# A change to a kernel

A Trainium2 kernel in raw Bass. Each change is traced through the code before it is run; then its result is given, and at the end why.

## The inputs

The reference program's inputs, by name, type and shape:

~~~text
L0_attn_x: float32 [2, 2048, 256]
L0_attn_f_in_w: float32 [1160, 256]
L0_attn_f_conv_w: float32 [640, 4]
L0_attn_f_conv_b: float32 [640]
L0_attn_f_dt_bias: float32 [8]
L0_attn_f_A_log: float32 [8]
L0_attn_f_Dp: float32 [8]
L0_attn_f_norm_w: float32 [512]
L0_attn_f_out_w: float32 [256, 512]
L0_attn_b_in_w: float32 [1160, 256]
L0_attn_b_conv_w: float32 [640, 4]
L0_attn_b_conv_b: float32 [640]
L0_attn_b_dt_bias: float32 [8]
L0_attn_b_A_log: float32 [8]
L0_attn_b_Dp: float32 [8]
L0_attn_b_norm_w: float32 [512]
L0_attn_b_out_w: float32 [256, 512]
L0_ffn_q_w: float32 [256, 256]
L0_ffn_k_w: float32 [256, 256]
L0_ffn_v_w: float32 [256, 256]
L0_ffn_out_w: float32 [256, 256]
L0_ffn_gate_w: float32 [256, 256]
L0_ffn_gate_b: float32 [256]
L0_ffn_scale_w: float32 [16, 16]
L0_ffn_n1_g: float32 [256]
L0_ffn_n1_b: float32 [256]
L0_ffn_n2_g: float32 [256]
L0_ffn_n2_b: float32 [256]
L0_ffn_moe_gate_w: float32 [256, 8]
L0_ffn_moe_gate_b: float32 [8]
L0_ffn_w1: float32 [8, 256, 512]
L0_ffn_b1: float32 [8, 512]
L0_ffn_ln_g: float32 [8, 512]
L0_ffn_ln_b: float32 [8, 512]
L0_ffn_w2: float32 [8, 512, 256]
L0_ffn_b2: float32 [8, 256]
L0_ffn_res_scale: float32 [8]
~~~

## The kernel

This version passes the check below. Parts that the changes do not touch are left out, as marked.

~~~python
from contextlib import ExitStack
import concourse.bass as bass
from concourse import mybir
from concourse.alu_op_type import AluOpType as ALU
F32 = mybir.dt.float32
BF16 = mybir.dt.bfloat16
U32 = mybir.dt.uint32
ACT = mybir.ActivationFunctionType
AX_X = mybir.AxisListType.X
P = 128
BATCH, SEQ, D = 2, 2048, 256
TOK = BATCH * SEQ
NCH = TOK // P
KD = D // P
BLK = 512
CPB = BLK // P
NBLK = TOK // BLK
BPS = SEQ // BLK
DI, NST, NH, HP = 512, 64, 8, 64
CI = DI // P
CX = (DI + 2 * NST) // P
TAPS = 4
EPS = 1e-5
AH, HD = 16, 16
NE, FF = 8, 512
FT = FF // P
class Signal:
    def __init__(self, sem, events, by):
        self.sem, self.events, self.by, self.raised = sem, list(events), by, 0
        self.value = {e: by * (i + 1) for i, e in enumerate(self.events)}
    def up(self, *event):
        e = event[0] if len(event) == 1 else event
        assert self.events[self.raised] == e, (self.events[self.raised], e)
        self.raised += 1
        return self.sem, self.by
    def at(self, *event):
        return self.sem, self.value[event[0] if len(event) == 1 else event]
    def all(self):
        return self.at(*self.events[-1]) if isinstance(self.events[-1], tuple) else self.at(self.events[-1])
# ... lines 40 to 42 left out
    def up(self):
        self.n += 1
        return self.sem, 1
    def last(self, back=0):
        return self.sem, self.n - back
class Sems:
    def __init__(self, nc):
        self.nc, self.raised = nc, []
    def engine(self, name):
        self.raised.append(self.nc.alloc_semaphore(name))
        return self.raised[-1]
    def events(self, name, events):
        return Signal(self.engine(name), events, 1)
    def own(self, name):
        return Own(self.engine(name))
    def dma(self, name, events):
        return Signal(self.nc.alloc_semaphore(name), events, 16)
# ... lines 60 to 63 left out
def heads(ap, n, w):
    return ap.rearrange("p (h q) -> p h q", h=n, q=w)
def over_last(ap, w):
    return ap.unsqueeze(2).to_broadcast([ap.shape[0], ap.shape[1], w])
def over_mid(ap, n):
    return ap.unsqueeze(1).to_broadcast([ap.shape[0], n, ap.shape[1]])
# ... lines 70 to 88 left out
def norm_and_steps(nc, sems, ctx, K, io, xnT, sp, cum_dram, w_in, chan, loaded):
    def sb(name, shape, dt=F32):
        return ctx.enter_context(nc.sbuf_tensor(name, shape, dt))
    def ps(name, shape, dt=F32):
        return ctx.enter_context(nc.psum_tensor(name, shape, dt))
# ... lines 94 to 106 left out
    cum = sp["cum"]
# ... lines 108 to 111 left out
    flip = ps("flip_psum", [P, NCH * NH])
    cump = ps("cum_psum", [P, 2, NCH * NH])
# ... lines 114 to 117 left out
    order = list(lagged((("stats", 0), ("turn", 1), ("steps", 2)), NBLK))
    turns = [(b, k) for b in range(NBLK) for k in range(KD)]
    x_load = [sems.dma(f"x_load{b}", [0]) for b in range(NBLK)]
    const_load = sems.dma("const_load", [0])
# ... lines 122 to 130 left out
    own = sems.own("stage1_vector")
    with nc.Block() as block:
        @block.sync
        def _(sp_):
            for b in range(NBLK):
                c = slice(b * CPB, (b + 1) * CPB)
                nc.sync.dma_start(x[:, c, :], xv[:, c, :]).then_inc(*x_load[b].up(0))
            for d in range(2):
                nc.sync.dma_start(chan[d][:, :], io[f"chan{d}"]).then_inc(*loaded["chan"].up(d))
            nc.sync.dma_start(w_in[:, :, :], io["w_in0"]).then_inc(*loaded["w_in"].up(0))
            sp_.wait_ge(*dve_steps.at("cum_t"))
            nc.sync.dma_start(cum_dram.rearrange("(a p) t -> p a t", p=P),
# ... lines 143 to 149 stand in the diff
            for b, k in turns:
                act.wait_ge(*turned.at(b, k))
                nc.scalar.copy(xnT[:, k, b * BLK:(b + 1) * BLK], tbank[(b * KD + k) % 3][:, :]).then_inc(*x_t.up(b, k))
            act.wait_ge(*dve_steps.at("softplus_in"))
            nc.scalar.activation(tmp[:, :, :], tmp[:, :, :], ACT.Exp).then_inc(*act_steps.up("exp"))
# ... lines 155 to 189 left out
            nc.tensor.matmul(flip[:, :], K["flip"], tmp[:, 1, :], start=True, stop=True).then_inc(*pe_steps.up("flip"))
            pe.wait_ge(*dve_steps.at("da"))
            nc.tensor.matmul(flat(cump), K["upto"], flat(da), start=True, stop=True).then_inc(*pe_steps.up("cum"))
            nc.tensor.matmul(flat(totp), K["ones"], flat(da), start=True, stop=True).then_inc(*pe_steps.up("tot"))
# ... lines 194 to 196 left out
                    t = nc.tensor.transpose(cum_t[:, d, k, :], cum[:, d, k * P:(k + 1) * P], K["ident"])
            t.then_inc(*pe_steps.up("cum_t"))
        @block.vector
        def _(ve):
# ... lines 201 to 219 left out
            bias = [dt_bias[:, d * NH:(d + 1) * NH].unsqueeze(1).to_broadcast([P, NCH, NH]) for d in range(2)]
# ... lines 221 to 236 left out
            nc.vector.scalar_tensor_tensor(sp["dt"][:, :, :], raw[:, :, :], 0.0, lg[:, :, :],
                                           ALU.max, ALU.add).then_inc(*own.up())
            ve.wait_ge(*own.last())
            for d in range(2):
                v = nc.vector.tensor_tensor(g3(da, d), g3(sp["dt"], d),
                                            neg_a[:, d * NH:(d + 1) * NH].unsqueeze(1).to_broadcast([P, NCH, NH]),
                                            ALU.mult)
# ... lines 244 to 250 stand in the diff
                                    ALU.subtract).then_inc(*dve_steps.up("rest"))
            ve.wait_ge(*pe_steps.at("cum_t"))
            nc.vector.tensor_copy(cumT[:, :, :, :], cum_t[:, :, :, :]).then_inc(*dve_steps.up("cum_t"))
        @block.gpsimd
        def _(po):
# ... lines 256 to 258 left out
BLOCKS = [(d, b, j) for d in range(2) for b in range(BATCH) for j in range(BPS)]
NB = len(BLOCKS)
NQ = NB * CPB
TILES_AT = [4, 0, 5], [1, 2, 6], [3, 7], [8]
def mamba_order():
# ... lines 264 to 266 left out
    for q in range(NQ):
        n, j = divmod(q, CPB)
        last, more, follows = j == CPB - 1, n + 1 < NB, q + 1 < NQ
# ... lines 270 to 288 left out
        if follows and last:
            yield "products", n + 1, q + 1
    yield "project_out", NB - 1, NQ - 1
def starts(q):
    return q % CPB == 0 and BLOCKS[q // CPB][2] == 0
def block_at(n):
    d, b, j = BLOCKS[n]
    return b * BPS + (j if d == 0 else BPS - 1 - j)
def chunk_at(q):
    n, j = divmod(q, CPB)
    return block_at(n) * CPB + (j if BLOCKS[n][0] == 0 else CPB - 1 - j)
def span(a, width, backward):
    if not backward:
        return slice(a, a + width)
    return slice(a + width - 1, a - 1 if a else None, -1)
def mamba(nc, sems, ctx, K, io, to_dram, cum_dram, xnT, sp, w_in, chan, loaded, acc):
    def sb(name, shape, dt=F32):
        return ctx.enter_context(nc.sbuf_tensor(name, shape, dt))
    def ps(name, shape, dt=F32):
        return ctx.enter_context(nc.psum_tensor(name, shape, dt))
    w_out = [sb(f"w_out{d}", [P, CI, D]) for d in range(2)]
    pre = sb("conv_in", [P, CX, TAPS - 1 + BLK])
    xs = sb("x_conv", [P, 2, CI, BLK])
    bc = sb("bc_conv", [P, BLK])
# ... lines 313 to 325 stand in the diff
    ce = sb("c_decayed", [P, 2, BLK])
    S = sb("state", [P, 2, DI // 2])
    ms = sb("mean_square", [P, 2])
    rrms = sb("rrms", [P, 2])
    rot = [ps(f"rot{i}", [P, BLK]) for i in range(3)]
    gb = ps("gb_psum", [P, BLK])
    xt = ps("xt_psum", [P, BLK])
    up = ps("state_psum", [P, BLK])
    yp = [ps(f"y_psum{i}", [P, BLK]) for i in range(2)]
# ... lines 335 to 341 stand in the diff
    chunks = lambda what: [q for _, q in of(what)]
    tiles = of("project")
    users = []
    for what, n, x in order:
# ... lines 346 to 352 stand in the diff
    def scan_of(what, d, q):
        g, n = chunk_at(q), NH // 2 if what == "etot" else NH
        return sp[what][:, d, g * n:(g + 1) * n]
# ... lines 356 to 367 stand in the diff
    c_spread = sems.events("c_decay_ready", [q for q in chunks("decays_to") if not starts(q)])
    m_exp = sems.events("decay_ready", chunks("decays"))
    bc_ready = sems.events("bc_ready", [n for n, _ in of("silu_x")])
    x_ready = sems.events("x_ready", [n for n, _ in of("silu_x")])
    z_ready = sems.events("z_ready", [n for n, _ in of("silu_z")])
    acc_act = sems.events("rows_stored", [q for q in range(NQ) if BLOCKS[q // CPB][0] == 0])
    scaled = sems.events("w_out_scaled", range(2))
    conv = sems.events("convolved", [(n, c) for n, c in tiles if c < CX])
    halo = sems.events("halo_ready", [(0, c) for c in range(CX)] + [(n + 1, c) for n, c in tiles
                                                                         if c < CX and n + 1 < NB])
    z_dve = sems.events("z_stored_vector", [(n, c) for n, c in tiles if c == CX + CI - 1])
    x_dt = sems.events("x_dt_ready", chunks("products"))
# ... lines 380 to 404 stand in the diff
            for d in range(2):
                nc.sync.dma_start(w_out[d][:, :, :], io[f"w_out{d}"]).then_inc(*w_out_load[d].up(0))
            sp_.wait_ge(*loaded["zeros"].at(0))
            for k in range(KD):
                nc.sync.dma_start(to_dram.rearrange("(t p) (k c) -> p t k c", p=P, k=KD)[:, :, k, :],
                                  over_mid(K["zeros"], TILES)).then_inc(*loaded["zero_rows"].up(k))
# ... lines 411 to 425 stand in the diff
                d, sl, ch = BLOCKS[n][0], n % 2, slice(x % CPB * P, (x % CPB + 1) * P)
                q, two = x, x % 2
                if what == "project":
                    c, user = x, ("tile", n, x)
                    if (n, c) == tiles[0]:
                        pe.wait_ge(*loaded["w_in"].at(0))
                    if n == NB // 2 and c == TILES_AT[0][0]:
                        pe.wait_ge(*w_in_load.at(0))
                    if user in before:
                        pe.wait_ge(*bank_read(before[user]))
                    col = DI + c * P if c < CX else (c - CX) * P
                    for k in range(KD):
                        m = nc.tensor.matmul(bank[user][:, :], w_in[:, k, col:col + P],
                                             xnT[:, k, span(block_at(n) * BLK, BLK, d)], start=(k == 0),
                                             stop=(k == KD - 1))
                    m.then_inc(*projected.up(n, c))
                if what == "products":
# ... lines 443 to 449 stand in the diff
                    for c in range(CI):
                        t = nc.tensor.transpose(xt[:, c * P:(c + 1) * P], xs[:, sl, c, ch], K["ident"])
                    t.then_inc(*products_x.up(q))
# ... lines 453 to 459 stand in the diff
                                             xdt[:, two, h * HP:(h + 1) * HP], M[:, two, h * P:(h + 1) * P],
                                             start=(h < 2), stop=starts(q), skip_group_check=True)
                    if not starts(q):
                        pe.wait_ge(*c_ready.at(q))
                        pe.wait_ge(*s_ready.at(q - 1))
                        for h in range(NH):
                            o, j = halves[h % 2], h // 2
                            m = nc.tensor.matmul(yp[two][o, j * P:(j + 1) * P], S[o, 1 - two, j * HP:(j + 1) * HP],
                                                 ce[o, two, j * P:(j + 1) * P], start=False, stop=True,
                                                 skip_group_check=True)
                    m.then_inc(*y_summed.up(q))
                    pe.wait_ge(*b_ready.at(q))
                    pe.wait_ge(*x_w.at(q))
                    for r in range(2):
                        m = nc.tensor.matmul(up[halves[r], 0:DI // 2], btok[:, two, :],
                                             xw[:, two, :].rearrange("p (j r c) -> p j r c", r=2, c=HP)[:, :, r, :],
                                             start=True, stop=True, skip_group_check=True)
# ... lines 477 to 491 stand in the diff
            for what, n, x in order:
                d, sl, q, two = BLOCKS[n][0], n % 2, x, x % 2
# ... lines 494 to 507 stand in the diff
                    if n >= 2 and x == CX:
                        act.wait_ge(*gated.at((n - 1) * CPB - 1))
                    nc.scalar.copy(zs[:, sl, x - CX, :], bank["tile", n, x][:, :]).then_inc(*z_act.up(n, x))
                if what == "silu_x":
                    act.wait_ge(*conv.at(n, CI))
# ... lines 513 to 517 left out
                    nc.scalar.activation(CT[0:NST, sl, :], bc[NST:P, :], ACT.Silu)
                    nc.scalar.activation(CT[NST:P, sl, :], bc[NST:P, :], ACT.Silu).then_inc(*bc_ready.up(n))
                    act.wait_ge(*conv.at(n, CI - 1))
                    nc.scalar.activation(xs[:, sl, :, :], xs[:, sl, :, :], ACT.Silu).then_inc(*x_ready.up(n))
                if what == "silu_z":
# ... lines 523 to 544 stand in the diff
                    nc.scalar.mul(acc[:, chunk_at(q), :], bank["rows", q][:, 0:D],
                                  rrms[:, two:two + 1]).then_inc(*acc_act.up(q))
# ... lines 547 to 552 stand in the diff
                    v = nc.vector.tensor_scalar_mul(w_out[d][:, c, :], w_out[d][:, c, :], nw(d, c))
                v.then_inc(*scaled.up(d))
            for c in range(CX):
                nc.vector.memset(pre[:, c, 0:TAPS - 1], 0.0).then_inc(*halo.up(0, c))
            for what, n, x in order:
                d, sl, ch = BLOCKS[n][0], n % 2, slice(x % CPB * P, (x % CPB + 1) * P)
# ... lines 559 to 572 stand in the diff
                            h = nc.vector.tensor_copy(pre[:, c, 0:TAPS - 1], pre[:, c, BLK:])
                        else:
                            h = nc.vector.memset(pre[:, c, 0:TAPS - 1], 0.0)
                        h.then_inc(*halo.up(n + 1, c))
                if what == "project" and x == CX + CI - 1:
# ... lines 578 to 588 stand in the diff
                        ve.wait_ge(*x_w.at(q - 2))
# ... lines 590 to 603 stand in the diff
                        v = nc.vector.tensor_copy(S[:, two, :], up[:, 0:DI // 2])
                    else:
                        ve.wait_ge(*s_decayed.at(q))
# ... lines 607 to 628 stand in the diff
                        ve.wait_ge(*rooted.at(q))
                        g = chunk_at(q)
                        nc.vector.scalar_tensor_tensor(acc[:, g, :], bank["rows", q][:, 0:D], rrms[:, two:two + 1],
                                                       acc[:, g, :], ALU.mult, ALU.add).then_inc(*acc_dve.up(q))
        @block.gpsimd
        def _(po):
            for what, n, x in order:
                d, sl, ch = BLOCKS[n][0], n % 2, slice(x % CPB * P, (x % CPB + 1) * P)
                q, two = x, x % 2
                if what == "products":
# ... lines 639 to 641 left out
                    nc.gpsimd.tensor_tensor(heads(xw[:, two, :], NH, HP), heads(xdt[:, two, :], NH, HP),
                                            over_last(scan_of("eto", d, q), HP), ALU.mult).then_inc(*x_w.up(q))
                    if not starts(q):
                        po.wait_ge(*c_spread.at(q))
# ... lines 646 to 657 stand in the diff
                        po.wait_ge(*y_summed.at(q - 1))
                        nc.gpsimd.tensor_tensor(heads(S[:, two, :], NH // 2, HP), heads(S[:, 1 - two, :], NH // 2, HP),
                                                over_last(scan_of("etot", d, q), HP),
# ... lines 661 to 667 stand in the diff
                    nc.gpsimd.tensor_tensor(sq[:, two, 0:2, :], sq[:, two, 0:2, :], sq[:, two, 2:4, :],
                                            ALU.add).then_inc(*pool_own.up())
                    po.wait_ge(*pool_own.last())
                    nc.gpsimd.tensor_tensor(sq[:, two, 0, :], sq[:, two, 0, :], sq[:, two, 1, :],
                                            ALU.add).then_inc(*squared.up(q))
                if what == "project_out":
                    po.wait_ge(*mean_read.at(q))
# ... lines 675 to 684 left out
HG = 4
# ... lines 686 to 689 left out
GROUPS = [(b, g) for b in range(BATCH) for g in range(NG)]
# ... lines 691 to 694 left out
class Stacks:
    def __init__(self, nc, sems, scope, srcT):
        def sb(name, shape, dt=F32):
            return scope.enter_context(nc.sbuf_tensor(name, shape, dt))[:]
# ... lines 699 to 706 left out
        self.ones = sb("ones_row", [MROWS, P], BF16)
        self.qk_dram = nc.dram_tensor("qk_rows", (2, P, 3, SEQ), BF16, kind="Internal").ap()
        blocks = [(n, s) for n in range(len(GROUPS)) for s in range(SB)]
        halves = [(n, j) for n in range(len(GROUPS)) for j in range(2)]
        self.loaded = sems.dma("w_qk_load", range(2))
        self.one = sems.events("ones_row_ready", [0])
        self.ones_in = sems.dma("ones_fill", [0])
        self.projected = sems.events("qk_projected", blocks)
# ... lines 715 to 749 left out
        for s, x, _, q in S.blocks(j):
# ... lines 751 to 767 left out
        for s, x, p, _ in S.blocks(j):
# ... lines 769 to 772 left out
        for s, x, p, _ in S.blocks(j):
# ... lines 774 to 784 left out
    (_, x0, _, q0), (_, x1, _, q1) = S.blocks(j)
# ... lines 786 to 795 left out
        for s, x, p, _ in S.blocks(j):
# ... lines 797 to 799 left out
        for s, x, p, _ in S.blocks(j):
# ... lines 801 to 804 left out
    for s, _, p, q in S.blocks(j):
# ... lines 806 to 809 left out
        for kind, row, of in (("q", 0, q), ("k", w, k)):
            nc.sync.dma_start(S.qk_dram[n % 2, row:row + w, :, s * BLK:(s + 1) * BLK],
                              p[of, :, :]).then_inc(*S.saved[s].up(n, kind))
def stack_on_sync(nc, sp_, S, n, t, scored):
# ... lines 814 to 819 left out
    for kind, dst, base, part in (("q", S.qs, 0, Q_TERMS[t]), ("k", S.ks, HG * HD, K_TERMS[t])):
        rows = S.qk_dram[slot, base:base + HG * HD, part, :].rearrange("(h r) c -> r h c", h=HG)
        nc.sync.dma_start(dst[t * HD:(t + 1) * HD, slot, :, :], rows).then_inc(*S.stacked[slot].up(n, t, kind))
def residual_and_values(nc, sems, ctx, K, io, mixed, srcT, S, V, src_mv, src_rstd, x1_dram, x1_saved):
    def sb(name, shape, dt=F32):
        return ctx.enter_context(nc.sbuf_tensor(name, shape, dt))
    def ps(name, shape, dt=F32):
        return ctx.enter_context(nc.psum_tensor(name, shape, dt))
# ... lines 828 to 841 left out
    order = []
# ... lines 843 to 852 left out
    users = [(what, n, j, i) for what, n, j, i in order if what in ("project", "scale")]
    bank = {u: sbank[i % 2] for i, u in enumerate(users)}
    before = {u: users[i - 2] for i, u in enumerate(users) if i >= 2}
    def bank_read(u):
        what, n, j, i = u
        return S.raw_in.at(n, 2 * j + i) if what == "project" else S.ez_in.at(n, j)
# ... lines 859 to 872 left out
    own = sems.own("stage3_vector")
# ... lines 874 to 1038 left out
def attention(nc, sems, ctx, K, S, V, attn):
    def sb(name, shape, dt=F32):
        return ctx.enter_context(nc.sbuf_tensor(name, shape, dt))
    def ps(name, shape, dt=F32):
        return ctx.enter_context(nc.psum_tensor(name, shape, dt))
# ... lines 1044 to 1054 left out
    order = list(attention_order())
    splits = ("project", "scale")
    users = [step for step in order if step[0] in ("max", "turn_rows", "turn_out", *splits)]
    bank = {u: rbank[i % 3] for i, u in enumerate(users)}
    before = {u: users[i - 3] for i, u in enumerate(users) if i >= 3}
# ... lines 1060 to 1078 left out
    def bank_read(step):
        what, n, j, i = step
        if what == "max":
            return maxed.at(n, j, i)
        if what == "turn_rows":
            return rows_stored.at(n)
        if what == "turn_out":
            return divided.at(n)
        return S.raw_in.at(n, 2 * j + i) if what == "project" else S.ez_in.at(n, j)
# ... lines 1088 to 1158 left out
                        t = nc.tensor.transpose(bank[step][:, c * P:(c + 1) * P], pvs[:, c * P:(c + 1) * P], K["ident"])
# ... lines 1160 to 1245 left out
    def sb(name, shape, dt=F32):
        return ctx.enter_context(nc.sbuf_tensor(name, shape, dt))
# ... lines 1248 to 1252 left out
    gb = sb("gate_b", [P, KD])
# ... lines 1254 to 1280 left out
    order = list(lagged((("load", 0), ("turn", 0), ("source", 1), ("gate", 1), ("project", 2), ("norm", 3),
                         ("route", 5), ("turn_xr", 4)), NBLK))
    halves = [(b, i) for b in range(NBLK) for i in range(2)]
# ... lines 1284 to 1291 left out
    gated = sems.events("gated", halves)
# ... lines 1293 to 1305 left out
    own = sems.own("stage5_vector")
# ... lines 1307 to 1404 left out
            nc.tensor.matmul(ranks[:, 0, :, :].rearrange("p g e -> p (g e)"), K["before"], hf, start=True, stop=True,
                             skip_group_check=True)
            nc.tensor.matmul(ranks[:, 1, :, :].rearrange("p g e -> p (g e)"), K["ones"], hf, start=True, stop=True,
                             skip_group_check=True).then_inc(*pe_rank.up(0))
# ... lines 1409 to 1530 left out
def experts(nc, sems, ctx, K, io, tile_w, tile_b, to_dram, from_dram, scattered, saved):
    def sb(name, shape, dt=F32):
        return ctx.enter_context(nc.sbuf_tensor(name, shape, dt))
    def ps(name, shape, dt=F32):
        return ctx.enter_context(nc.psum_tensor(name, shape, dt))
    W = sb("expert_w", [P, RING, WROW])
# ... lines 1537 to 1550 left out
    order = [("fetch", i) for i in range(RING - 2)]
# ... lines 1552 to 1571 left out
    own = sems.own("stage6_vector")
    with nc.Block() as block:
# ... lines 1574 to 1610 left out
                        t = nc.tensor.transpose(tb[two][:, k * P:(k + 1) * P], xg[:, s, k * P:(k + 1) * P], K["ident"])
# ... lines 1612 to 1625 left out
                        t = nc.tensor.transpose(gp[two][:, c * P:(c + 1) * P], hb[:, two, c * P:(c + 1) * P], K["ident"])
# ... lines 1627 to 1637 left out
        def _(act):
            for what, i in order:
# ... lines 1640 to 1645 left out
                if what == "second":
# ... lines 1647 to 1651 left out
                    for c in range(FT):
                        e = nc.scalar.activation(gT[:, two, c, :], gp[two][:, c * P:(c + 1) * P], ACT.Gelu,
                                                 scale=W[:, s, o + c:o + c + 1],
                                                 bias=W[:, s, o + FT + c:o + FT + c + 1])
# ... lines 1656 to 1685 left out
def finish_tokens(nc, sems, ctx, K, io, xr, wsum, pos, from_dram, x1_dram, out, saved):
    def sb(name, shape, dt=F32):
        return ctx.enter_context(nc.sbuf_tensor(name, shape, dt))
# ... lines 1689 to 1696 left out
    order = list(lagged((("weigh", 0), ("center", 1), ("norm2", 2), ("norm2_stats", 3), ("last", 4), ("residual", 5)),
                        NBLK))
# ... lines 1699 to 1710 left out
    own = sems.own("stage7_vector")
    with nc.Block() as block:
# ... lines 1713 to 1723 left out
        def _(po):
# ... lines 1725 to 1730 left out
            for what, b in order:
# ... lines 1732 to 1735 left out
                if what == "norm2":
                    rows = sel[:, b * CPB:(b + 1) * CPB, :]
# ... lines 1738 to 1740 left out
        def _(ve):
            for what, b in order:
                rows = sel[:, b * CPB:(b + 1) * CPB, :]
# ... lines 1744 to 1774 left out
        def _(act):
            nc.scalar.dma_start(rowsv[:, :, :], io["n2"]).then_inc(*n2_load.up(0))
            for what, b in order:
                if what in ("center", "last"):
                    i = norm_of[what]
                    act.wait_ge(*shifted[i].at(b))
                    for c in range(CPB):
                        row = sel[:, b * CPB + c, :]
# ... lines 1783 to 1794 stand in the diff
    i = np.arange(P)
    t["ident"][i, i] = 1
    t["flip"][i, P - 1 - i] = 1
    t["upto"][:] = i[:, None] <= i[None, :]
# ... lines 1799 to 1804 stand in the diff
        sems = Sems(nc)
        x1_dram = nc.dram_tensor("x1_scratch", (P, NCH, D), F32, kind="Internal").ap()
        to_dram = nc.dram_tensor("expert_rows", (TILES * P, D), F32, kind="Internal").ap()
        cum_dram = nc.dram_tensor("cum_rows", (2 * NCH * NH, P), F32, kind="Internal").ap()
        from_dram = nc.dram_tensor("expert_results", (TILES * P, D), F32, kind="Internal").ap()
        def sb(scope, name, shape, dt=F32):
            return scope.enter_context(nc.sbuf_tensor(name, shape, dt))
        main = sb(ctx, "tokens", [P, NCH, D])
# ... lines 1813 to 1833 stand in the diff
                norm_and_steps(nc, sems, stage, K, io, turned, sp, cum_dram, w_in, chan, loaded)
            with ExitStack() as stage:
                mamba(nc, sems, stage, K, io, to_dram, cum_dram, turned, sp, w_in, chan, loaded, main)
        sems.clear()
# ... lines 1838 to 1856 left out
def layout(a):
# ... lines 1858 to 1861 left out
    def rows(v):
# ... lines 1863 to 1897 left out
def kernel(**inputs):
# ... lines 1899 to 1902 left out
    io = {n: nc.dram_tensor("in_" + n, v.shape, mybir.dt.from_np(v.dtype), kind="ExternalInput").ap()
# ... lines 1904 to 1908 left out
~~~

## The check

Each version is built for the chip and then run in the instruction-level simulator with its race detector on. The run must end, and the outputs must be finite and agree with the reference within bounds. A version can fail by a data race, a semaphore race, a deadlock, NaN or inf, wrong values, a read of memory that it has not written, or a refusal by the build. The simulator fills memory that was never written with NaN and refuses most reads of bytes that still belong to an earlier tile.

## Change 1, to the kernel above

~~~diff
--- before.py
+++ after.py
@@ -143,7 +143,8 @@
                               cumT[:, :, :, :].rearrange("p d k t -> p (d k) t")).then_inc(*loaded["cum_rows"].up(0))
         @block.scalar
         def _(act):
-            nc.scalar.dma_start(K["all"], io["consts"]).then_inc(*const_load.up(0))
+            nc.scalar.dma_start(K["all"], io["consts"][:, 0:C_KEPT]).then_inc(*const_load.up(0))
+            nc.scalar.dma_start(K["mask"], io["consts"][:, C_KEPT:]).then_inc(*loaded["mask"].up(0))
             nc.scalar.dma_start(wdt[:, :, :], io["w_dt"]).then_inc(*dt_load.up(0))
             nc.scalar.dma_start(dt_bias[:, :], io["dt_bias"]).then_inc(*dt_load.up(1))
             nc.scalar.dma_start(a_log[:, :], io["a_log"]).then_inc(*dt_load.up(2))
@@ -244,7 +245,6 @@
             v.then_inc(*dve_steps.up("da"))
             ve.wait_ge(*pe_steps.at("cum"))
             nc.vector.tensor_copy(cum[:, :, :], cump[:, :, :]).then_inc(*dve_steps.up("cum"))
-            nc.vector.tensor_scalar_mul(sp["ncum"][:, :, :], cump[:, :, :], -1.0)
             ve.wait_ge(*dve_steps.at("cum"))
             ve.wait_ge(*pe_steps.at("tot"))
             nc.vector.tensor_tensor(rest[:, :, :], totp[:, :, :], cum[:, :, :],
@@ -313,13 +313,12 @@
     BT = sb("b_t", [NST, 2, BLK])
     CT = sb("c_t", [P, 2, BLK])
     zs = sb("z_gate", [P, 2, CI, BLK])
-    xd = sb("x_skip", [P, 2, CI, P])
-    ypre = sb("y_pre", [P, 2, CI, P])
+    xd = sb("x_skip", [P, 2, CI, BLK])
     yg = sb("y_gated", [P, 2, CI, P])
     sq = sb("y_squares", [P, 2, CI, P])
-    cum = sb("cum_rows_in", [P, 3, NH * P])
+    cum = sb("cum_rows_in", [P, 2, NH * P])
     M = sb("decay", [P, 2, NH * P])
-    gm = sb("cb_masked", [P, 2, P])
+    cum2 = sb("cum_pairs_in", [P, 2, BLK])
     btok = sb("b_tok", [P, 2, NST])
     xdt = sb("x_dt", [P, 2, DI])
     xw = sb("x_w", [P, 2, DI])
@@ -335,7 +334,7 @@
     tap = lambda d, c, i: chan[d][:, c * TAPS + i:c * TAPS + i + 1]
     cbias = lambda d, c: chan[d][:, CX * TAPS + c:CX * TAPS + c + 1]
     o1 = CX * (TAPS + 1)
-    dp = lambda d: chan[d][:, o1:o1 + CI]
+    dp = lambda d, c: chan[d][:, o1 + c:o1 + c + 1]
     nw = lambda d, c: chan[d][:, o1 + CI + c:o1 + CI + c + 1]
     order = list(mamba_order())
     of = lambda *names: [(n, x) for what, n, x in order if what in names]
@@ -346,7 +345,7 @@
         if what == "project":
             users.append(("tile", n, x))
         if what == "project_out":
-            users += [("mean", x), ("rows", x)]
+            users.append(("rows", x))
     bank = {u: rot[i % 3] for i, u in enumerate(users)}
     before = {u: users[i - 3] for i, u in enumerate(users) if i >= 3}
     halves = [slice(r * NST, (r + 1) * NST) for r in range(2)]
@@ -356,12 +355,11 @@
     w_out_load = [sems.dma(f"w_out_load{d}", [0]) for d in range(2)]
     w_in_load = sems.dma("w_in_load1", [0])
     projected = sems.events("projected", tiles)
-    cum_load = [sems.dma(f"cum_rows_load{i}", range(i, NQ, 3)) for i in range(3)]
+    cum_load = [sems.dma(f"cum_rows_load{i}", range(i, NQ, 2)) for i in range(2)]
     products_g = sems.events("products_cb", chunks("products"))
     products_x = sems.events("x_turned_chunk", chunks("products"))
     y_summed = sems.events("y_summed", chunks("across"))
     s_summed = sems.events("state_summed", chunks("across"))
-    mean_summed = sems.events("mean_summed", chunks("project_out"))
     rows_out = sems.events("rows_projected", chunks("project_out"))
     conv_in = sems.events("conv_in_stored", [(n, c) for n, c in tiles if c < CX])
     z_act = sems.events("z_stored_scalar", [(n, c) for n, c in tiles if CX <= c < CX + CI - 1])
@@ -380,25 +378,25 @@
     m_ready = sems.events("m_ready", chunks("products"))
     b_ready = sems.events("b_tok_ready", chunks("products"))
     s_ready = sems.events("state_ready", chunks("across"))
-    y_read = sems.events("y_read", chunks("across"))
     gated = sems.events("y_gated_ready", chunks("across"))
     mean_read = sems.events("mean_read", chunks("project_out"))
     acc_dve = sems.events("rows_added", [q for q in range(NQ) if BLOCKS[q // CPB][0] == 1])
     clamped = sems.events("decays_clamped", chunks("decays_to"))
-    skip = sems.events("x_skip_ready", chunks("products"))
+    skip = sems.events("x_skip_ready", [n for n, _ in of("silu_z")])
+    y_skip = sems.events("y_skip_added", chunks("across"))
+    pair_load = [sems.dma(f"cum_pairs_load{i}", [(q, r) for q in range(i, NQ, 2) for r in range(2)]) for i in range(2)]
     x_w = sems.events("x_w_ready", chunks("products"))
     c_ready = sems.events("c_decayed_ready", [q for q in chunks("products") if not starts(q)])
     s_decayed = sems.events("state_decayed", [q for q in chunks("across") if not starts(q)])
     squared = sems.events("squares_ready", chunks("across"))
     rooted = sems.events("rrms_ready", chunks("project_out"))
     own = sems.own("mamba_vector")
+    act_own = sems.own("mamba_scalar")
     pool_own = sems.own("mamba_pool")
     def bank_read(user):
-        if user[0] == "mean":
-            return mean_read.at(user[1])
         if user[0] == "rows":
             return (acc_act if BLOCKS[user[1] // CPB][0] == 0 else acc_dve).at(user[1])
-        return (conv_in if user[2] < CX else z_act if user[2] < CX + CI - 1 else z_dve).at(*user[1:])
+        return (conv if user[2] < CX else z_act if user[2] < CX + CI - 1 else z_dve).at(*user[1:])
     with nc.Block() as block:
         @block.sync
         def _(sp_):
@@ -411,15 +409,20 @@
             sp_.wait_ge(*loaded["cum_rows"].at(0))
             for q in range(NQ):
                 g = (BLOCKS[q // CPB][0] * NCH + chunk_at(q)) * NH
-                if q >= 3:
-                    sp_.wait_ge(*clamped.at(q - 3))
-                    if not starts(q - 3):
-                        sp_.wait_ge(*c_spread.at(q - 3))
+                if q >= 2:
+                    sp_.wait_ge(*clamped.at(q - 2))
                 if q == NQ // 2:
                     sp_.wait_ge(*projected.at(NB // 2 - 1, TILES_AT[-1][-1]))
                     nc.sync.dma_start(w_in[:, :, :], io["w_in1"]).then_inc(*w_in_load.up(0))
-                nc.sync.dma_start(cum[:, q % 3, :], cum_dram[g:g + NH, :].rearrange("h t -> (h t)").unsqueeze(0)
-                                  .to_broadcast([P, NH * P])).then_inc(*cum_load[q % 3].up(q))
+                nc.sync.dma_start(cum[:, q % 2, :], cum_dram[g:g + NH, :].rearrange("h t -> (h t)").unsqueeze(0)
+                                  .to_broadcast([P, NH * P])).then_inc(*cum_load[q % 2].up(q))
+                if q >= 2 and not starts(q - 2):
+                    sp_.wait_ge(*c_spread.at(q - 2))
+                for r in range(2):
+                    rows = cum_dram[g:g + NH, :].rearrange("(j r) t -> r j t", r=2)[r]
+                    nc.sync.dma_start(heads(cum2[halves[r], q % 2, :], NH // 2, P),
+                                      rows.unsqueeze(0).to_broadcast([NST, NH // 2, P])
+                                      ).then_inc(*pair_load[q % 2].up(q, r))
         @block.tensor
         def _(pe):
             for what, n, x in order:
@@ -443,7 +446,7 @@
                     if q % CPB == 0:
                         pe.wait_ge(*x_ready.at(n))
                     if q:
-                        pe.wait_ge(*b_ready.at(q - 1))
+                        pe.wait_ge(*m_ready.at(q - 1))
                     nc.tensor.matmul(gb[:, 0:P], BT[:, sl, ch], CT[0:NST, sl, ch], start=True, stop=True)
                     nc.tensor.transpose(gb[:, P:P + NST], BT[:, sl, ch],
                                         K["ident"][0:NST, 0:NST]).then_inc(*products_g.up(q))
@@ -453,7 +456,7 @@
                 if what == "across":
                     pe.wait_ge(*m_ready.at(q))
                     if q >= 2:
-                        pe.wait_ge(*y_read.at(q - 2))
+                        pe.wait_ge(*gated.at(q - 2))
                     for h in range(NH):
                         o = HP * (h % 2)
                         m = nc.tensor.matmul(yp[two][o:o + HP, (h // 2) * P:(h // 2 + 1) * P],
@@ -477,15 +480,14 @@
                     m.then_inc(*s_summed.up(q))
                 if what == "project_out":
                     pe.wait_ge(*squared.at(q))
-                    pe.wait_ge(*bank_read(before["mean", q]))
-                    nc.tensor.matmul(bank["mean", q][:, 0:1], sq[:, two, 0, :], K["over_di"], start=True,
-                                     stop=True).then_inc(*mean_summed.up(q))
+                    pe.wait_ge(*bank_read(before["rows", q]))
+                    nc.tensor.matmul(bank["rows", q][:, D:D + 1], sq[:, two, 0, :], K["over_di"], start=True,
+                                     stop=True, skip_group_check=True)
                     if q % (NQ // 2) == 0:
                         pe.wait_ge(*scaled.at(d))
-                    pe.wait_ge(*bank_read(before["rows", q]))
                     for c in range(CI):
                         m = nc.tensor.matmul(bank["rows", q][:, 0:D], yg[:, two, c, :], w_out[d][:, c, :],
-                                             start=(c == 0), stop=(c == CI - 1))
+                                             start=False, stop=(c == CI - 1), skip_group_check=True)
                     m.then_inc(*rows_out.up(q))
         @block.scalar
         def _(act):
@@ -494,14 +496,10 @@
                 if what == "project" and x < CX:
                     act.wait_ge(*projected.at(n, x))
                     act.wait_ge(*halo.at(n, x))
-                    nc.scalar.copy(pre[:, x, TAPS - 1:], bank["tile", n, x][:, :])
-                    if x == CI and n >= 1:
-                        act.wait_ge(*bc_ready.at(n - 1))
-                    if x == 0 and n >= 2:
-                        act.wait_ge(*products_x.at((n - 1) * CPB - 1))
-                        act.wait_ge(*skip.at((n - 1) * CPB - 1))
-                    out = xs[:, sl, x, :] if x < CI else bc[:, :]
-                    nc.scalar.activation(out, bank["tile", n, x][:, :], ACT.Identity, bias=cbias(d, x),
+                    t = bank["tile", n, x]
+                    nc.scalar.copy(pre[:, x, TAPS - 1:], t[:, :]).then_inc(*act_own.up())
+                    act.wait_ge(*act_own.last())
+                    nc.scalar.activation(t[:, :], t[:, :], ACT.Identity, bias=cbias(d, x),
                                          scale=tap(d, x, TAPS - 1)).then_inc(*conv_in.up(n, x))
                 if what == "project" and CX <= x < CX + CI - 1:
                     act.wait_ge(*projected.at(n, x))
@@ -523,22 +521,20 @@
                     act.wait_ge(*z_act.at(n, CX + CI - 2))
                     act.wait_ge(*z_dve.at(n, CX + CI - 1))
                     nc.scalar.activation(zs[:, sl, :, :], zs[:, sl, :, :], ACT.Silu).then_inc(*z_ready.up(n))
+                    act.wait_ge(*x_ready.at(n))
+                    if n >= 2:
+                        act.wait_ge(*y_skip.at((n - 1) * CPB - 1))
+                    for c in range(CI):
+                        e = nc.scalar.mul(xd[:, sl, c, :], xs[:, sl, c, :], dp(d, c))
+                    e.then_inc(*skip.up(n))
                 if what == "decays_to" and not starts(q):
-                    act.wait_ge(*cum_load[q % 3].at(q))
+                    act.wait_ge(*pair_load[q % 2].at(q, 1))
                     if q >= 2:
                         act.wait_ge(*y_summed.at(q - 2))
-                    for r in range(2):
-                        e = nc.scalar.activation(heads(ce[halves[r], two, :], NH // 2, P),
-                                                 cum[halves[r], q % 3, :].rearrange("p (j r t) -> p j r t", r=2, t=P)
-                                                 [:, :, r, :], ACT.Exp)
-                    e.then_inc(*c_spread.up(q))
+                    nc.scalar.activation(ce[:, two, :], cum2[:, q % 2, :], ACT.Exp).then_inc(*c_spread.up(q))
                 if what == "decays":
                     act.wait_ge(*clamped.at(q))
-                    for h in range(NH):
-                        t = slice(h * P, (h + 1) * P)
-                        e = nc.scalar.activation(M[:, two, t], M[:, two, t], ACT.Exp,
-                                                 bias=scan_of("ncum", d, q)[:, h:h + 1])
-                    e.then_inc(*m_exp.up(q))
+                    nc.scalar.activation(M[:, two, :], M[:, two, :], ACT.Exp).then_inc(*m_exp.up(q))
                 if what == "project_out" and d == 0:
                     act.wait_ge(*rows_out.at(q))
                     act.wait_ge(*rooted.at(q))
@@ -547,6 +543,7 @@
         @block.vector
         def _(ve):
             ve.wait_ge(*loaded["chan"].all())
+            ve.wait_ge(*loaded["mask"].at(0))
             for d in range(2):
                 ve.wait_ge(*w_out_load[d].at(0))
                 for c in range(CI):
@@ -559,14 +556,20 @@
                 q, two = x, x % 2
                 if what == "project" and x < CX:
                     c = x
+                    t = bank["tile", n, c]
                     out = xs[:, sl, c, :] if c < CI else bc[:, :]
                     ve.wait_ge(*conv_in.at(n, c))
-                    for t in range(TAPS - 2, -1, -1):
-                        if t < TAPS - 2:
-                            ve.wait_ge(*own.last())
-                        v = nc.vector.scalar_tensor_tensor(out, pre[:, c, t:t + BLK], tap(d, c, t), out, ALU.mult,
-                                                           ALU.add)
-                        v.then_inc(*(own.up() if t else conv.up(n, c)))
+                    for i in range(TAPS - 2, 0, -1):
+                        nc.vector.scalar_tensor_tensor(t[:, :], pre[:, c, i:i + BLK], tap(d, c, i), t[:, :], ALU.mult,
+                                                       ALU.add).then_inc(*own.up())
+                        ve.wait_ge(*own.last())
+                    if c == CI and n >= 1:
+                        ve.wait_ge(*bc_ready.at(n - 1))
+                    if c == 0 and n >= 2:
+                        ve.wait_ge(*products_x.at((n - 1) * CPB - 1))
+                        ve.wait_ge(*skip.at(n - 2))
+                    nc.vector.scalar_tensor_tensor(out, pre[:, c, 0:BLK], tap(d, c, 0), t[:, :], ALU.mult,
+                                                   ALU.add).then_inc(*conv.up(n, c))
                     if n + 1 < NB:
                         ve.wait_ge(*conv.at(n, c))
                         if BLOCKS[n + 1][2]:
@@ -578,11 +581,15 @@
                     ve.wait_ge(*projected.at(n, x))
                     nc.vector.tensor_copy(zs[:, sl, x - CX, :], bank["tile", n, x][:, :]).then_inc(*z_dve.up(n, x))
                 if what == "decays_to":
-                    ve.wait_ge(*cum_load[q % 3].at(q))
+                    ve.wait_ge(*cum_load[q % 2].at(q))
                     if q >= 2:
                         ve.wait_ge(*y_summed.at(q - 2))
-                    nc.vector.tensor_tensor(heads(M[:, two, :], NH, P), heads(cum[:, q % 3, :], NH, P),
-                                            over_last(scan_of("cum", d, q), P), ALU.min).then_inc(*clamped.up(q))
+                    for h in range(NH):
+                        t = slice(h * P, (h + 1) * P)
+                        v = nc.vector.scalar_tensor_tensor(M[:, two, t], cum[:, q % 2, t],
+                                                           scan_of("cum", d, q)[:, h:h + 1], K["mask"], ALU.subtract,
+                                                           ALU.min)
+                    v.then_inc(*clamped.up(q))
                 if what == "products":
                     ve.wait_ge(*products_x.at(q))
                     if q >= 2:
@@ -590,14 +597,12 @@
                         ve.wait_ge(*y_summed.at(q - 2))
                     nc.vector.tensor_tensor(heads(xdt[:, two, :], NH, HP), heads(xt[:, :], NH, HP),
                                             over_last(scan_of("dt", d, q), HP), ALU.mult).then_inc(*x_dt.up(q))
-                    nc.vector.tensor_tensor(gm[:, two, :], gb[:, 0:P], K["upto"], ALU.mult).then_inc(*own.up())
                     if q >= 2:
                         ve.wait_ge(*s_summed.at(q - 2))
                     nc.vector.tensor_copy(btok[:, two, :], gb[:, P:P + NST]).then_inc(*b_ready.up(q))
                     ve.wait_ge(*m_exp.at(q))
-                    ve.wait_ge(*own.last())
                     mm = heads(M[:, two, :], NH, P)
-                    nc.vector.tensor_tensor(mm, mm, over_mid(gm[:, two, :], NH), ALU.mult).then_inc(*m_ready.up(q))
+                    nc.vector.tensor_tensor(mm, mm, over_mid(gb[:, 0:P], NH), ALU.mult).then_inc(*m_ready.up(q))
                 if what == "across":
                     ve.wait_ge(*s_summed.at(q))
                     if starts(q):
@@ -607,22 +612,23 @@
                         v = nc.vector.tensor_tensor(S[:, two, :], up[:, 0:DI // 2], S[:, two, :], ALU.add)
                     v.then_inc(*s_ready.up(q))
                     ve.wait_ge(*y_summed.at(q))
-                    ve.wait_ge(*skip.at(q))
-                    nc.vector.tensor_tensor(ypre[:, two, :, :], heads(yp[two][:, :], CI, P), xd[:, two, :, :],
-                                            ALU.add).then_inc(*y_read.up(q))
+                    if q % CPB == 0:
+                        ve.wait_ge(*skip.at(n))
+                    y = heads(yp[two][:, :], CI, P)
+                    nc.vector.tensor_tensor(y, y, xd[:, sl, :, ch], ALU.add).then_inc(*y_skip.up(q))
                     if q % CPB == 0:
                         ve.wait_ge(*z_ready.at(n))
                     if q >= 2:
                         ve.wait_ge(*rows_out.at(q - 2))
                         ve.wait_ge(*squared.at(q - 2))
-                    ve.wait_ge(*y_read.at(q))
-                    nc.vector.tensor_tensor(yg[:, two, :, :], ypre[:, two, :, span(0, P, d)],
+                    ve.wait_ge(*y_skip.at(q))
+                    nc.vector.tensor_tensor(yg[:, two, :, :], y[:, :, span(0, P, d)],
                                             zs[:, sl, :, span(q % CPB * P, P, d)], ALU.mult).then_inc(*gated.up(q))
                 if what == "project_out":
-                    ve.wait_ge(*mean_summed.at(q))
+                    ve.wait_ge(*rows_out.at(q))
                     if q >= 2:
                         ve.wait_ge(*rooted.at(q - 2))
-                    nc.vector.tensor_scalar_add(ms[:, two:two + 1], bank["mean", q][:, 0:1],
+                    nc.vector.tensor_scalar_add(ms[:, two:two + 1], bank["rows", q][:, D:D + 1],
                                                 EPS).then_inc(*mean_read.up(q))
                     if d == 1:
                         ve.wait_ge(*rows_out.at(q))
@@ -646,12 +652,6 @@
                         ceh = heads(ce[:, two, :], NH // 2, P)
                         nc.gpsimd.tensor_tensor(ceh, ceh, over_mid(CT[:, sl, ch], NH // 2),
                                                 ALU.mult).then_inc(*c_ready.up(q))
-                    if q >= 2:
-                        po.wait_ge(*y_read.at(q - 2))
-                    if q % CPB == 0:
-                        po.wait_ge(*x_ready.at(n))
-                    nc.gpsimd.tensor_tensor(xd[:, two, :, :], xs[:, sl, :, ch], over_last(dp(d), P),
-                                            ALU.mult).then_inc(*skip.up(q))
                 if what == "across":
                     if not starts(q):
                         po.wait_ge(*s_ready.at(q - 1))
@@ -661,7 +661,7 @@
                                                 ALU.mult).then_inc(*s_decayed.up(q))
                     po.wait_ge(*gated.at(q))
                     if q >= 2:
-                        po.wait_ge(*mean_summed.at(q - 2))
+                        po.wait_ge(*rows_out.at(q - 2))
                     nc.gpsimd.tensor_tensor(sq[:, two, :, :], yg[:, two, :, :], yg[:, two, :, :],
                                             ALU.mult).then_inc(*pool_own.up())
                     po.wait_ge(*pool_own.last())
@@ -1783,12 +1783,13 @@
                         v = nc.scalar.activation(row, row, ACT.Identity, bias=shift[:, b % 2, i, c:c + 1],
                                                  scale=rstd[:, b % 2, i, c:c + 1])
                     v.then_inc(*normed[i].up(b))
-C_PARTS = [("ident", P), ("flip", P), ("upto", P), ("ones", P), ("before", P), ("over_di", 1)]
+C_PARTS = [("ident", P), ("flip", P), ("upto", P), ("ones", P), ("before", P), ("over_di", 1), ("mask", P)]
 C_AT, _at = {}, 0
 for _n, _w in C_PARTS:
     C_AT[_n] = (_at, _w)
     _at += _w
 C_WIDTH = _at
+C_KEPT = C_AT["mask"][0]
 def constants():
     import numpy as np
     t = {n: np.zeros((P, w), np.float32) for n, w in C_PARTS}
@@ -1799,6 +1800,7 @@
     t["ones"][:] = 1
     t["before"][:] = i[:, None] < i[None, :]
     t["over_di"][:] = 1.0 / DI
+    t["mask"][:] = np.where(i[:, None] <= i[None, :], 0.0, -1e30)
     return np.concatenate([t[n] for n, _ in C_PARTS], axis=1)
 def build(nc, io, out):
     with ExitStack() as ctx:
@@ -1813,21 +1815,22 @@
         turned = sb(ctx, "tokens_t", [P, KD, TOK])
         src_mv = sb(ctx, "src_mv", [P, NCH, 2])
         src_rstd = sb(ctx, "src_rstd", [P, NCH])
-        cf = sb(ctx, "const_f32", [P, C_WIDTH])
-        K = {n: cf[:, C_AT[n][0]:C_AT[n][0] + C_AT[n][1]] for n, _ in C_PARTS}
+        cf = sb(ctx, "const_f32", [P, C_KEPT])
+        K = {n: cf[:, C_AT[n][0]:C_AT[n][0] + C_AT[n][1]] for n, _ in C_PARTS if n != "mask"}
         K["all"] = cf[:, :]
         K["identb"] = sb(ctx, "const_ident_bf16", [P, P], BF16)[:, :]
         K["power"] = sb(ctx, "minus_half", [P, 1])[:, :]
         K["zeros"] = sb(ctx, "zeros", [P, P])[:, :]
         loaded = {"chan": sems.dma("chan_load", range(2)), "w_in": sems.dma("w_in_load0", [0]),
                   "zeros": sems.events("zeros_ready", [0]), "zero_rows": sems.dma("zero_rows", range(KD)),
-                  "cum_rows": sems.dma("cum_rows_save", [0])}
+                  "cum_rows": sems.dma("cum_rows_save", [0]), "mask": sems.dma("mask_load", [0])}
         x1_saved = sems.dma("x1_save", range(NBLK))
         scattered = sems.dma("scatter", range(NCH))
         saved = [sems.dma(f"expert_save{i}", range(i, TILES, 2)) for i in range(2)]
         with ExitStack() as scan:
-            sp = {n: sb(scan, "scan_" + n, [P, 2, NCH * NH]) for n in ("dt", "eto", "cum", "ncum")}
+            sp = {n: sb(scan, "scan_" + n, [P, 2, NCH * NH]) for n in ("dt", "eto", "cum")}
             sp["etot"] = sb(scan, "scan_etot", [P, 2, NCH * NH // 2])
+            K["mask"] = sb(scan, "causal_mask", [P, P])[:, :]
             w_in = sb(scan, "w_in", [P, KD, 2 * DI + 2 * NST])
             chan = [sb(scan, f"chan{d}", [P, CX * (TAPS + 1) + 2 * CI]) for d in range(2)]
             with ExitStack() as stage:
~~~

### Trace

1. The diff in order.
 - Constants: DMA split into `K["all"]` (0:C_KEPT) and `K["mask"]`, semaphore `mask_load`; `ncum` removed.
 - Buffers: `xd` becomes [P,2,CI,BLK]; `ypre` and `gm` go; `cum` has 2 slots; `cum2` [P,2,BLK] is new. `dp` takes a tile index.
 - `mean` leaves the rotating banks; tile banks are released by `conv`.
 - Semaphores: `cum_load` mod 2, `pair_load` mod 2 with events (q, r), `skip` per block, `y_skip`, `act_own`; `y_read` and `mean_summed` go.
 - Sync: waits for `cum` slots change, and two pair DMAs per q are added.
 - PE: gb waits for `m_ready`, yp for `gated`, and the mean shares the rows bank at column D.
 - ScalarE: in-place PSUM tap, `xd` multiply, single-call exps.
 - VectorE: taps in PSUM, masked min, `gb` read directly, skip added in PSUM.
 - Pool: skip multiply removed, `rows_out` wait.

2. Mask. C_KEPT is 5·128+1 = 641, so `consts[:, C_KEPT:]` is [128,128], matching `causal_mask`. The tile is created in the `scan` scope before `norm_and_steps` issues the DMA. VectorE, its only reader, runs `ve.wait_ge(*loaded["mask"].at(0))` first. The dict omits mask from `cf`, so no slice of `cf` goes out of range. Closed.

3. Decay values. The old code formed min(cum_t, cum_s) − cum_s, that is min(diff, 0). The new one forms min(diff, mask), with mask 0 for s ≤ t and −1e30 otherwise. Exp of −1e30 gives 0, the product with finite gb is 0, and `K["upto"]` carried the same triangle. No inf arises.

4. Conv in PSUM. ScalarE copies t into `pre` with `act_own.up()`, waits, then rewrites t in place and raises `conv_in`. VectorE's taps i=2,1 write t from `pre` (SBUF) and t: one PSUM input, fp32 output, legal by the Trainium skill's PSUM page. Each is followed by `own.last()`. The last tap i=0 writes `out`. Are t's next writers held? `bank_read` now returns `conv`, raised by the last reader of t, so PE cannot enter early. The next ScalarE write of `pre` waits `halo.at(n+1, c)`, raised after `conv`. Closed.

5. `xs` reuse. For n=2, c=0 (the first x tile in TILES_AT), VectorE waits `products_x.at(3)` and `skip.at(0)`. Chunk 3 is the last of block 0, and `skip(0)` covers ScalarE's four multiplies. `bc` is guarded at c=4 by `bc_ready(n-1)`. ScalarE's wait `x_ready.at(n)` inside silu_z needs silu_x earlier in the order; the `mamba_order` lines that place both are left out. `xd` slot n%2 waits `y_skip.at((n-1)*CPB-1)`; for n=2 that is q=3, the last reader of block 0. Closed for reuse.

6. gb and yp. PE's products(q) waits `m_ready(q-1)`; in VectorE order this follows both the btok copy and the gb read. yp[two] is rewritten after `gated(q-2)`, the last read. The in-place add has y in PSUM and xd in SBUF, then waits `y_skip.at(q)` before reading y reversed. The only PSUM operands on VectorE are single ones. Closed.

7. Rows bank. The mean matmul has start=True on column 256, clearing the bank's written bits over all four quadrants. The c=0 rows matmul with start=False finds columns 0..255 clear and overwrites; c=1..3 add. This agrees with the Trainium skill's PSUM page on `first_mm`. VectorE reads column D after `rows_out`. The bank's release by `acc_act` or `acc_dve` follows `rooted`, hence `mean_read`. ScalarE cannot read beside VectorE's mean read, because it waits `rooted`. Closed.

8. `cum` slots. At q=2, `sp_.wait_ge(*clamped.at(0))` precedes the DMA into slot 0; clamped(0) follows `cum_load[0].at(0)`, so both the earlier write and its read are over. `c_spread` no longer reads `cum`. At q=63, clamped(61) does the same. Closed.

9. `cum2` slots. At q=3, slot 1: `starts(1)` is false, so sync waits `c_spread.at(1)`. ScalarE raised that after `pair_load[1].at(1, 1)` = 32, so both old writes and the read are complete. For a middle q such as 10, c_spread(8) works likewise. What of a q whose q−2 starts a sequence? Starts are q = 0, 16, 32, 48. At q=2, `if q >= 2 and not starts(q - 2)` is false, so no `c_spread` wait exists. The question is whether another wait covers the q=0 pair DMAs.

10. Following q=0: sync issues cum(0) on `cum_load[0]`, then pair (0,0) and (0,1) on `pair_load[0]`, both into `cum2[halves[r], 0, :]`. The only consumer wait on `pair_load` is under `if what == "decays_to" and not starts(q)`, so nothing waits for values 16 or 32. At q=2 sync waits `clamped.at(0)`; VectorE raised it after `cum_load[0].at(0)`, which says nothing of `pair_load[0]`. Sync then issues pair (2,0) and (2,1) into the same bytes of slot 0.

11. Does being issued later on the sync queue order the writes? The Trainium skill's DMA page states that two DMAs on one engine and queue are not ordered in their writes; only the completion semaphore gives order. ScalarE at q=2 waits for 64, all four completions, so the count itself is sound. The two writers of `cum2[:, 0, :]` nevertheless have no edge between them, and an old row may land over the new one. The same pattern repeats at q=18, 34 and 50.

12. Could clamped(0) still imply it by some longer path? VectorE's chain before clamped(0) holds `cum_load[0]`, conv and the w_out and mask loads; ScalarE's first `pair_load` wait is at q=1, on `pair_load[1]`. No printed path reaches pair (0, r).

13. Weighing: masks, banks, accumulation flags and the reused SBUF slots hold. The unguarded second write to `cum2` slot 0 is present on every schedule as a missing order, first at q=2, though the values usually come out right. SBUF growth is about 5.5 KiB (xd +12, cum2 +4, mask +0.5, less cum 4, ypre 4, gm 1, ncum 2), and the total cannot be formed. The forecast is a data race between pair DMAs (0, r) and (2, r).

Verdict before the run: it fails with a data race (chance of passing: 12 in 100).

### Result

The version failed with a data race.

~~~text
RaceCondition: Single-core race (core 0)
WRITE(cum_pairs_in) without proper synchronization with prior op WRITE(cum_pairs_in) that updates cum_pairs_load0 to 16, but this WRITE only waited on cum_pairs_load0 >= 0. Both are SDMA packets (numbered per (queue, engine) ring, over the whole run, in the order their producers registered them): prior is packets on HWDGE queue of SP (qSPDynamicHW) engines 0,1,2,3,4,5,6,7,8,9,10,11,12,13,14,15 (#17 on engine 0); current is packets on HWDGE queue of SP (qSPDynamicHW) engines 0,1,2,3,4,5,6,7,8,9,10,11,12,13,14,15 (#23 on engine 0): same ring (engine 0), but no packet from #17 up to (not includin [cut]
Prior Instruction I-526 :  SP DMACopy out=[dt.float32@cum_pairs_in_set:[[1024, 64], [128, 4], [1, 128]]] in=[dt.float32@cum_rows_set:[[0, 64], [256, 4], [1, 128]]] queue=qSPDynamicHW mode=Copy oob_is_err=True cce_op=AluOpType.bypass single_packet=False ant_dge_precooked=False  update:S[cum_pairs_load0]+=16
Current Instruction I-533 :  SP DMACopy out=[dt.float32@cum_pairs_in_set:[[1024, 64], [128, 4], [1, 128]]] in=[dt.float32@cum_rows_set+2048:[[0, 64], [256, 4], [1, 128]]] queue=qSPDynamicHW mode=Copy oob_is_err=True cce_op=AluOpType.bypass single_packet=False ant_dge_precooked=False  update:S[cum_pairs_load0]+=16
~~~

## Trying a fix

Steps 10 and 11 found this fault. I-526 and I-533 are the half-0 pair DMAs of q=0 and q=2; the printed ring numbers, #17 and #23, do not order writes. Sync must wait for `pair_load[0]` at 32, and likewise after chunks 16, 32 and 48.

~~~diff
--- before.py
+++ after.py
@@ -417,6 +417,9 @@
                 nc.sync.dma_start(cum[:, q % 2, :], cum_dram[g:g + NH, :].rearrange("h t -> (h t)").unsqueeze(0)
                                   .to_broadcast([P, NH * P])).then_inc(*cum_load[q % 2].up(q))
-                if q >= 2 and not starts(q - 2):
-                    sp_.wait_ge(*c_spread.at(q - 2))
+                if q >= 2:
+                    if starts(q - 2):
+                        sp_.wait_ge(*pair_load[q % 2].at(q - 2, 1))
+                    else:
+                        sp_.wait_ge(*c_spread.at(q - 2))
                 for r in range(2):
                     rows = cum_dram[g:g + NH, :].rearrange("(j r) t -> r j t", r=2)[r]
~~~

At q=2, 18, 34 and 50 sync now waits for every pair transfer counted so far, so both halves have landed before the slot is rewritten. These waits depend only on DMAs already issued, so they add no deadlock, and later increments come after them. Other chunks keep `c_spread`, and no buffer grows. The remaining risk is a race or wrong value that the first message hid; the printed PSUM and slot reuses recount as guarded. Chance of passing: 87 in 100.

The patched version deadlocked.

~~~text
DeadlockException: Deadlock detected!
simulate(): machine quiescent with 7 timeline(s) still parked — deadlock:
  Core 0: ACT waits for PE, PE waits for SP, SP waits for DVE, DVE waits for ACT.
  Core 0: ACT is stuck at I-4294 (EventSemaphore, just before kernel.py:503): projected (Sem132) is 72 and must be >= 73. PE I-2112 (Matmult, kernel.py:444) would add 1, but comes 2 instructions after I-2110, where PE is stuck; 71 more instructions would add to it.
  Core 0: PE is stuck at I-2110 (EventSemaphore, just before kernel.py:444): w_in_load1 (Sem131) is 0 and must be >= 16. SP I-683 (DMACopy, kernel.py:416) would add 16, but comes 1 instruction after I-682, where SP is stuck.
[cut]
~~~

### A second try, on top of the first

The race on `cum_pairs_in` is not reported again; a deadlock that it likely hid now shows. ACT wants `projected` 73, and eight blocks of nine tiles make 72, so 73 is the first tile of block 8. PE waits there for `w_in_load1`, raised by I-683. The cut hides SP's semaphore, but the chain says that SP waits for DVE, and of the two waits before I-683 only `clamped.at(30)` is DVE's. DVE likely reaches `decays_to` 30 only after tile (8, 4), and so waits for ACT. Cutting `cum` to two slots set this off: at q=32 the old code waited for chunk 29. The weight load needs only `projected.at(7, 8)`, so it has to come before the slot wait. Moving it keeps both slots guarded and restores the old bound, chunk 29.

~~~diff
--- before.py
+++ after.py
@@ -410,9 +410,9 @@
             for q in range(NQ):
                 g = (BLOCKS[q // CPB][0] * NCH + chunk_at(q)) * NH
-                if q >= 2:
-                    sp_.wait_ge(*clamped.at(q - 2))
                 if q == NQ // 2:
                     sp_.wait_ge(*projected.at(NB // 2 - 1, TILES_AT[-1][-1]))
                     nc.sync.dma_start(w_in[:, :, :], io["w_in1"]).then_inc(*w_in_load.up(0))
+                if q >= 2:
+                    sp_.wait_ge(*clamped.at(q - 2))
                 nc.sync.dma_start(cum[:, q % 2, :], cum_dram[g:g + NH, :].rearrange("h t -> (h t)").unsqueeze(0)
                                   .to_broadcast([P, NH * P])).then_inc(*cum_load[q % 2].up(q))
~~~

Before the load sync now waits at most for `clamped` and `c_spread` of chunk 29, which the passing kernel also required, and for `projected` at 72, already reached. PE can then start block 8, and `clamped.at(30)` follows. The load still comes after the last read of the old weights, and no buffer or count changes. What remains is the second direction, where a hidden race or wrong value could show. Chance of passing: 84 in 100.

The patched version passed the check.

The run confirms that both faults are gone in the simulator; the patched version was not run on a chip. It cures them and keeps two `cum` slots. It keeps the unread pair loads of chunks 0, 16, 32 and 48, and a later reload waits for them. "every pair transfer counted so far" is too wide: only those of `pair_load[0]`. The place of `decays_to` 30 in DVE's order was a guess at left-out lines.

## Why change 1 failed

The deciding rule comes from the Trainium skill's DMA page: writes of two DMAs on one queue are not ordered without the completion semaphore. By that page a chip could keep an old row for q=2 (not run).

Before the change there was no separate pair buffer. ScalarE read `cum` itself, and VectorE waited for its load at every chunk, starts included, before raising `clamped`, so the wait on `clamped` covered every earlier write of the slot.

The second fault follows from another rule: a queue waits in program order, so a wait for a free slot also holds back everything issued after it. With three slots the weight load at q=32 stood behind chunk 29. With two it stood behind chunk 30, whose clamping likely comes after the first tile of block 8 on VectorE, and that tile needs the weights. A ring made shorter by one slot moves such a wait one chunk later, so each unrelated load behind it has to be checked for a cycle.

The trace in hindsight. The forecast of a data race was right. Steps 9 to 12 decided it. Repeats at 18, 34 and 50 and the growth of 5.5 KiB recount as stated. The trace did not find the deadlock: step 8 followed the two `cum` slots for races and did not ask what else waits behind `clamped` at q=32. Step 5 rested partly on the left-out `mamba_order` lines, as it said. The remark in step 13 that values "usually come out right" is a guess. The patched version leaves the PSUM taps, the shared rows bank and the skip changes as the change made them, so its pass supports those parts too, for the simulator only.

To carry over. When a DMA load into a reused slot is issued on every trip but consumed only on some, check that each unconsumed load is still known to be complete before its slot is loaded again, as by a wait for its own completion. A wait on a DMA issued earlier on the same queue does not supply that order. When a ring loses a slot, check also what else its queue issues behind the slot wait, which now asks for a later chunk.
